# A change to a kernel

A Trainium2 kernel in raw Bass. Each change is traced through the code before it is run; then its result is given, and at the end why.

## The kernel

This version passes the check below. Parts that the changes do not touch are left out, as marked.

~~~python
import concourse.bass as bass
from concourse import mybir
from contextlib import ExitStack
P = 128
EPS = 1e-05
def macaron_kernel(nc, x, context, Wq, Wk, Wv, Wout, bout, gate_w, gate_b, expert_bias, w1, b1, w2, b2, out):
    fp32, f32r, i32, bf16, fp16 = (mybir.dt.float32, mybir.dt.float32r, mybir.dt.int32, mybir.dt.bfloat16,
                                   mybir.dt.float16)
    ALU = mybir.AluOpType
    ACT = mybir.ActivationFunctionType
    AX = mybir.AxisListType
    ds = bass.ds
    N = x.shape[0] * x.shape[1]
    D = x.shape[2]
    T = N // P
    KEYS = context.shape[0] * context.shape[1]
    KC = KEYS // P
    C = context.shape[2]
    H = Wq.shape[1] // D
# ... lines 20 to 26 left out
    G = 4
# ... lines 28 to 33 left out
    R = 12
# ... lines 35 to 44 left out
    slots = nc.dram_tensor("slots", [(E * REGION + EMPTY) * P, ROW], fp32, kind="Internal").ap()
    slot_tiles = slots.rearrange("(j p) w -> p j w", p=P)
    ctx = ExitStack()
    with ctx:
        def sb(name, shape, dt, where=ctx):
            return where.enter_context(nc.sbuf_tensor(name, shape, dt))
# ... lines 51 to 54 left out
        W1H = sb("w1_hi", [P, E, F], fp16)
        W1L = sb("w1_lo", [P, E, F], fp16)
        W2RAW = sb("w2_raw", [P, E, FC, D], fp32)
        W2HL = sb("w2_hi_lo", [P, E, FC, 2, D], fp16)
        XSN = sb("slot_xn", [P, 2, D], fp32)
        XTH = sb("slot_xT_hi", [P, 2, P], fp16)
        XTL = sb("slot_xT_lo", [P, 2, P], fp16)
        PICK = sb("row_picks", [P, E, P], bf16)
        BIAS = sb("bias_planes", [P, F + D], bf16)
        MH = sb("m_hi", [P, H, KEYS], fp16)
        ML = sb("m_lo", [P, H, KEYS], fp16)
        VWH = sb("vw_hi", [P, H, KC, D], fp16)
        VWL = sb("vw_lo", [P, H, KC, D], fp16)
        MRAW = sb("m_raw", [P, H, KEYS], fp32)
        VWRAW = sb("vw_raw", [P, H, KC * D], fp32)
# ... lines 70 to 72 left out
        BEFORE = sb("before", [P, P], bf16)
# ... lines 74 to 104 left out
        SEL = sb("sel", [P, SLOTS, E], fp32)
        ONF = sb("ones_f", [P, 1], fp32)
        NM = sb("neg_max", [P, 4], fp32)
        NMS = sb("neg_max_unscaled", [P, 4], fp32)
        BOUND = sb("bounds", [P, 3], fp32)
        BEXP = sb("bound_exponents", [P, 3], i32)
        BEXF = sb("bound_exponents_f", [P, 3], fp32)
        BSUM = sb("bound_quarters", [P, 2], fp32)
        SCI = sb("scale_bits", [P, 2], i32)
        UNI = sb("unscale_bits", [P, 2], i32)
        SQW = sb("squares_of_ww", [P, 2], bf16)
        SQ2 = sb("squares_of_w2", [P, 3], bf16)
        WMAX = sb("w1_then_w2_largest_column", [P, 2], fp32)
        WEXP = sb("w1_then_w2_exponents", [P, 2], i32)
        WSCE = sb("w1_then_w2_scale_exponents", [P, 2], i32)
        WSCI = sb("w1_then_w2_scale_bits", [P, 2], i32)
        HSC = sb("h_scale", [P, 1], fp32)
        TOTAL = sb("rows_of_experts", [P, E], fp32)
        YUNE = sb("y_unscale_exponent", [P, 1], i32)
        YUNI = sb("y_unscale_bits", [P, 1], i32)
        SU = sb("row_sum", [P, 4], fp32)
        RI = sb("row_inv", [P, 4], fp32)
        with ExitStack() as prep:
            WSQ = sb("w_squares", [P, 8, F], bf16, prep)
            BIAS32 = sb("b1_b2_rows", [P, F + D], fp32, prep)
            WSQ_REST = sb("room_1", [P, 384], fp32, prep)
            GM = sb("gate_w_mean", [E, 2], fp32, prep)
            GB = sb("gate_b", [P, E], fp32, prep)
            EB = sb("expert_bias", [P, E], fp32, prep)
            OHA = sb("onehot_first", [P, T, E], bf16, prep)
            SUMS = sb("onehot_sums", [P, 2, E], bf16, prep)
            LG0 = sb("logits_first", [P, HALF, E], fp32, prep)
            MX0 = sb("row_max_first", [P, HALF], fp32, prep)
            RANK = sb("rank", [P, HALF], fp32, prep)
            RNI = sb("rank_int", [P, 2, HALF], i32, prep)
            LOF = sb("rank_low", [P, T], fp16, prep)
            HIF = sb("rank_high_rows", [P, T], fp32, prep)
            SWT = sb("start_by_tile", [P, T, E], fp32, prep)
            SIDF = sb("first_slot_of_row", [P, T], fp32, prep)
            SIDX = sb("slot_of_row", [P, T], fp16, prep)
            IOT = sb("iota_h", [P, P], fp16, prep)
            VALF = sb("row_number", [P, T], fp32, prep)
            VAL = sb("row_code", [P, T], fp16, prep)
            OHLX = sb("onehot_low_rest", [P, CH, P], fp16, prep)
            ISF = sb("row_of_slot_f", [P, 3, SLOTS], fp32, prep)
            GWR = sb("gate_w", [E, D], fp32, prep)
            BN0 = sb("bn_first", [P, CH, 6], fp32, prep)
            CTX = sb("ctx", [P, KC, C], fp32, prep)
            CM = sb("ctx_mean", [C, 2], fp32, prep)
            CTXT = sb("ctxT", [C, KEYS], fp32, prep)
            CTXK = sb("ctxT_sharp", [C, KEYS], fp32, prep)
# ... lines 156 to 170 stand in the diff
        OHS = [XNB[:, :, :].rearrange("p s q -> p (s q)").bitcast(fp16)[:, c * CH * SLOTS:(c + 1) * CH * SLOTS]
               .rearrange("p (t j) -> p t j", t=CH) for c in range(NCH)]
        WQR, WKR, WVR, WOR = (HEADS[0:n, k, :].rearrange("p (h q) -> p h q", h=H) for k, n in enumerate((P, C, C, P)))
        MSC, VSC = (SCI[:, k:k + 1].bitcast(fp32) for k in range(2))
        MUN, VUN = (UNI[:, k:k + 1].bitcast(fp32) for k in range(2))
        SQUARES = [MH[0:C, 2 * k:2 * k + 2, :].rearrange("c h k -> c (h k)").bitcast(bf16)
                   .rearrange("c (h d) -> c h d", h=H) for k in range(2)]
        WW = ML[0:C, :, :].rearrange("c h k -> c (h k)").bitcast(fp32).rearrange("c (h s d) -> c h s d", h=H, s=2)
        CTXSQ = VWH[0:C, 0, :, :].rearrange("p c d -> p (c d)").bitcast(bf16)
        W2H, W2L = (W2HL[:, :, :, k, :] for k in range(2))
        W1S, W2S = (WSCI[:, k:k + 1].bitcast(fp32) for k in range(2))
        YUN = YUNI[:, :].bitcast(fp32)
        OHL = [XS[:, :, :].rearrange("p r w -> p (r w)").bitcast(fp16)[:, c * CH * P:(c + 1) * CH * P]
               .rearrange("p (t q) -> p t q", t=CH) for c in range(NCH - 1)] + [OHLX[:, :, :]]
        BK = [ctx.enter_context(nc.psum_tensor(f"bank{i}", [P, 512], fp32)) for i in range(8)]
        W2_PARTS = [range(0, 3), range(3, 6), range(6, E)]
        x_in = [sem(f"x_in{k}") for k in range(NCH)]
        gate_in, small_in, bout_in, ctx_in = sem("gate_w_in"), sem("small_in"), sem("bout_in"), sem("ctx_in")
        attw_in = [sem(f"attw_in{k}") for k in range(2)]
        w1_in, w2_in = [sem(f"w1_in{k}") for k in range(E // 2)], [sem(f"w2_in{k}") for k in range(len(W2_PARTS))]
        xs_out = sem("x_stats_out")
        memsets, consts_ready, fill_ready = sem("memsets"), sem("consts_ready"), sem("fill_ready")
        gate_scale_step, gate_ps, gate_ready = sem("gate_bias_and_weights_then_scales"), sem("gate_ps"), sem("gate_ready")
        w1_hi, w1_lo, w2_hi, w2_lo = sem("w1_hi"), sem("w1_lo"), sem("w2_hi"), sem("w2_lo")
        w_squares, w2_squares = sem("w1_b1_squares"), sem("w2_squares")
        w_sums_ps, w_scale_step, s_yhi = sem("w1_b1_w2_sums_ps"), sem("w_scale_step"), sem("y_hi_added")
        totals_kept = sem("totals_kept")
        bias_zero, bias_in, bias_step, bias_scaled = (sem("bias_zero"), sem("bias_in"), sem("bias_planes_step"),
                                                      sem("b1_then_b2_scaled"))
        w2_lo_pool = sem("w2_lo_by_pool")
        head_kept, head_hi = sem("m_then_vw_kept"), sem("m_then_vw_hi")
        ctxT_norms_ps, ctxT_squares, ctx_mean, ctxK_ready = (sem("ctxT_then_norms_ps"), sem("ctxT_then_squares"), sem("ctx_mean_ready"),
                                                    sem("ctxT_sharp_ready"))
        wT_ps, wT_ready, ww_ps, ww_ready = sem("wT_ps"), sem("wT_ready"), sem("ww_ps"), sem("ww_ready")
        m_ps, vw_ps = sem("m_ps"), sem("vw_ps")
        m_lo, vw_lo = sem("m_lo"), sem("vw_scaled_then_lo")
        neg_max_ready = sem("neg_max_unscaled_ready")
        pool_passed = sem("pool_passed")
        x_bn, x_agg, x_ve, x_rstd, x_shift = (sem("x_bn"), sem("x_mean_var"), sem("x_var_eps"), sem("x_rstd"),
                                              sem("x_shift"))
        x_T, xT_kept, x_logits = sem("x_T"), sem("xT_kept"), sem("x_logits")
        pick_step, picked, sums_ready = sem("pick_step"), sem("picked"), sem("sums_ready")
        rank0_ps, rank0_step, low_ready = sem("rank0_ps"), sem("rank0_step"), sem("onehot_low_ready")
        place_step, place_ready, place_ps, islot_ready = (sem("place_step"), sem("place_ready"), sem("place_ps"),
                                                          sem("row_of_slot_ready"))
        packed_ready = sem("packed_row_ready")
        ln_bn, ln_agg, ln_ve, ln_rstd, ln_shift, ln_xn, ln_T = (
            sem(n) for n in ("ln_bn", "ln_agg", "ln_ve", "ln_rstd", "ln_shift", "ln_xn", "ln_T"))
        xn_first = sem("xn_first_half")
        x2_bn, x2_agg, x2_ve, x2_rstd, x2_shift = (sem("x2_bn"), sem("x2_mean_var"), sem("x2_var_eps"),
                                                   sem("x2_rstd"), sem("x2_shift"))
        x2_T, x2T_kept, x2_logits = sem("x2_T"), sem("x2T_kept"), sem("x2_logits")
        onehot_step, onehot_ready, sum_ready = sem("onehot_step"), sem("onehot_ready"), sem("sum_ready")
        rank_ps, ranked, pos_step, pos_ready = sem("rank_ps"), sem("ranked"), sem("pos_step"), sem("pos_ready")
        sorted_rows = [sem(f"sorted_rows{k}") for k in range(2)]
        total_ps = sem("total_ps")
        table_step = [sem(f"table_step{r}") for r in range(2)]
        routed = sem("routed")
        tail_ready, tail_filled = sem("tail_ready"), sem("tail_filled")
        slot_in = [sem(f"slot_in{k}") for k in range(R)]
        x1_out = sem("x1_out")
        pool_moved = [sem(f"slot_gathered_then_scattered{k}") for k in range(R)]
        s_xn, s_xT, s_xhi, s_xlo, s_h, s_hhi, s_hlo, s_y, s_fin = (
            sem(n) for n in
            ("slot_xn_ready", "slot_xT_ps", "slot_xT_hi_ready", "slot_xT_lo_ready", "hT_ps", "hT_hi_ready",
             "hT_lo_ready", "y_ps", "slot_done"))
        x1_in = [sem("x1_first"), sem("x1_rest"), sem("x1_last")]
        xT_hi, xT_lo = sem("xT_hi_ready"), sem("xT_lo_ready")
        scores, neg_max, probs, row_inv, normed = (sem("scores"), sem("neg_max_ready"), sem("probs_ready"),
                                                   sem("row_inv_ready"), sem("probs_normed"))
        pT_ps, pT_hi, pT_lo, av = sem("probsT_ps"), sem("probsT_hi_ready"), sem("probsT_lo_ready"), sem("av_done")
        o_kept, oT_ps, x2_ready = sem("o_kept"), sem("oT_ps"), sem("x2_ready")
# ... lines 243 to 249 stand in the diff
        BEFORE_FFN = H - 2
        LOGITS, RANKS0, RANKS, TOTALS = 0, P, 0, 64
        TOTAL_BANK, PLACE_BANK, RANK_BANK = 1, 0, 7
        EARLY_GROUP = NG - 3
        EARLY = (EARLY_GROUP + 1) * G - (E - 1)
        LATE = SLOTS - EARLY
        BATCHES = [*range(0, EARLY, BATCH), *range(EARLY, SLOTS, BATCH)]
        W1_SUMS, W1_SQUARES = E + 1, E + 1
        W_SUMS_BANK, W1_PLACE, W2_PLACE = 1, slice(F // 2, F), slice(F // 4, F // 4 + 3)
        W1_SQUARES_AT = {0: [0, 1], 1: [2, 3], 2: [4, 5], 3: [6, 7]}
        WEIGHTS_SUMMED, WEIGHTS_SCALED, PICKS_MADE = 2, 7, 5
        CTX_SQUARED, CTX_NORMED, WW_SQUARED = 2, 3, 5
        CTX_SUMMED, WW_SUMMED = 2, 3
        GATE_STEPS, SCALED = 5, 12
        ROW_STEP, STAT_STEP, LOGIT_STEP, RANK_STEP = 1, 2, 4, 7
        SCALES_AT, NORMS = 8, 3 * P
        LEAST_EXP = 77
        M_QUARTERS, V_QUARTERS = 4 * 1 - 14 + 1, 1
        EMPTY_LINKS, EARLY_LINKS = 12, 13
        def router_bank(g, step=0):
            if g < NG - 1:
                return RANK_BANK
            return 5 + step if step <= STAT_STEP else (step - 1) % 2
        def rounds(slot, first=0):
            for n in range(first, UNITS + LAG_AV):
                slot(n)
        def score_bank(u):
            return BK[u % 2] if u < FIRST_UNITS else BK[(6, 0, 1)[(u - FIRST_UNITS) % 3]]
        def turn_bank(job):
            return 4 + job % 2 if job else 1
        def unit(u):
            return 0 <= u < UNITS
        def after(n, s, back):
            g = n // HG - back
            return [g] if n % HG == s and 0 <= g < NG else []
        def ahead(n, s):
            return after(n, s, -1)
        def tiles(step, lags, first=0):
            for m in range(first, SLOTS + lags):
                step(m)
        def wait_rows(eng, r, j):
            eng.wait_ge(s_fin, SLOTS * r + j + 1)
        def h_bank(j):
            return BK[2 + j % 4]
        def live(m, lag):
            return 0 <= m - lag < SLOTS
        def users(k):
            return (SLOTS - 1 - k) // R + 1
        registers = [0]
        def register_of(eng, at, top):
            registers[0] += 1
            reg = eng.alloc_register(f"loaded{registers[0]}")
            eng.reg_load(reg, at)
# ... lines 303 to 328 left out
        def split_at(m, lag):
            k, odd = divmod(m - lag - SPLIT_STEP, 2)
            return [divmod(k, 2)] if not odd and 0 <= k < 2 * H else []
# ... lines 332 to 336 left out
        def _(sp):
# ... lines 338 to 344 left out
            def load_heads(k):
                hs = slice(H // 2 * k, H // 2 * (k + 1))
                sp.dma_start(WQR[:, hs, :], Wq.rearrange("d (h q) -> d h q", h=H)[:, hs, :]).then_inc(attw_in[k], 16)
                sp.dma_start(WKR[:, hs, :], Wk.rearrange("c (h q) -> c h q", h=H)[:, hs, :]).then_inc(attw_in[k], 16)
                sp.dma_start(WVR[:, hs, :], Wv.rearrange("c (h q) -> c h q", h=H)[:, hs, :]).then_inc(attw_in[k], 16)
                sp.dma_start(WOR[:, hs, :], Wout.rearrange("(h p) q -> p h q", h=H)[:, hs, :]).then_inc(attw_in[k], 16)
# ... lines 351 to 412 left out
        def _(pool):
# ... lines 414 to 453 left out
            for c in range(NCH):
                own = slice(CH * c, CH * c + CH)
# ... lines 456 to 478 left out
            def vw_low(h):
# ... lines 480 to 484 left out
                apart(pool, pool_passed)
                pool.tensor_tensor(VWL[:, h, :, :].rearrange("p c d -> p (c d)"), VWRAW[:, h, :],
                                   VWH[:, h, :, :].rearrange("p c d -> p (c d)"), ALU.subtract)\
                    .then_inc(vw_lo, 1)
            def w2_low(e):
                done = 2 * e
                pool.wait_ge(w2_hi, e + 1)
                apart(pool, pool_passed)
                pool.tensor_scalar(W2RAW[:, e, :, :], W2RAW[:, e, :, :], W2S, 1.0, ALU.mult, ALU.mult)\
                    .then_inc(w2_lo_pool, 1)
                pool.wait_ge(w2_lo_pool, done + 1)
                apart(pool, pool_passed)
                pool.tensor_tensor(W2L[:, e, :, :], W2RAW[:, e, :, :], W2H[:, e, :, :], ALU.subtract)\
                    .then_inc(w2_lo_pool, 1)
            LEAD = 8
            for j in range(LEAD):
                gather(j)
            for j in range(SLOTS):
                gather(j + LEAD)
                if j in POOL_LOWS:
                    w2_low(j)
                for h, part in split_at(j + 5, 1):
                    if part == 1:
                        vw_low(h)
                if j == MOMENTS_AT - 4:
                    ln_power(0)
            def x2_power(g):
                own = slice(G * g, G * g + G)
                pool.wait_ge(x2_ve, g + 1)
                apart(pool, pool_passed)
                pool.tensor_tensor(ROWS[:, own, RSTD], ROWS[:, own, RSTD], NHALF[:, 0:G], ALU.pow)\
                    .then_inc(x2_rstd, 1)
            def sort_tile(g, i):
                if i == 0:
                    pool.wait_ge(pos_ready, g + 1)
                    pool.wait_ge(x2_shift, g + 1)
                    apart(pool, pool_passed)
                pool.indirect_dma_start(slots, bass.IndirectOffsetOnAxis(ap=POS[g % 2][:, i:i + 1], axis=0),
                                        ROWS[:, G * g + i, :], None).then_inc(sorted_rows[g % 2], 16)
            def slot(n):
                if n and unit(n - 1):
                    u = n - 1
                    pool.wait_ge(row_inv, u + 1)
                    apart(pool, pool_passed)
                    pool.tensor_scalar(PR[:, u % 4, :], PR[:, u % 4, :], RI[:, u % 4:u % 4 + 1], 2.0 ** P_BITS,
                                       ALU.mult, ALU.mult).then_inc(normed, 1)
                for g in ahead(n, 12):
                    ln_power(g)
                for i in range(G):
                    for g in after(n, 6 + 2 * i, 2):
                        sort_tile(g, i)
# ... lines 536 to 542 stand in the diff
                    x2_power(NG - 1)
                if RANK_STEP < m <= RANK_STEP + G // 2:
                    for i in range(2):
                        sort_tile(NG - 1, 2 * (m - RANK_STEP - 1) + i)
                if live(m, 6):
                    j = m - 6
                    wait_rows(pool, 1, j)
                    apart(pool, pool_passed)
                    pool.indirect_dma_start(
                        out_rows, bass.IndirectOffsetOnAxis(ap=XS[:, j % R, ID:ID + 1].bitcast(i32), axis=0),
                        XS[:, j % R, 0:D], None, bounds_check=N - 1, oob_is_err=False).then_inc(pool_moved[j % R], 16)
            tiles(step, 6)
        @block.scalar
        def _(act):
            act.dma_start(GWR[:, :], gate_w).then_inc(gate_in, 16)
            act.dma_start(GB[:, :], gate_b.partition_broadcast(P)).then_inc(small_in, 16)
            act.dma_start(EB[:, :], expert_bias.partition_broadcast(P)).then_inc(small_in, 16)
            act.dma_start(CTX[:, :, :], context.rearrange("b m c -> (b m) c").rearrange("(k p) c -> p k c", p=P))\
                .then_inc(ctx_in, 16)
            act.wait_ge(bias_zero, 1)
            for k in PLANES:
                act.dma_start(BIAS32[k:k + E, 0:F], b1).then_inc(bias_in, 16)
                act.dma_start(BIAS32[k:k + E, F:F + D], b2).then_inc(bias_in, 16)
            def xT_keep(q):
                act.wait_ge(x_T, q + 1)
                if q >= 2:
                    act.wait_ge(x_logits, q - 1)
                act.activation(XTC[q % 2], BK[XT_BANK[q % 2]][:, :], ACT.Copy).then_inc(xT_kept, 1)
            def wT_evac(h):
                act.wait_ge(wT_ps, h + 1)
                if h:
                    act.wait_ge(ww_ps, h)
                act.activation(WT[:, :], BK[WT_BANK][:, 0:P + 2 * C], ACT.Copy).then_inc(wT_ready, 1)
            def ww_evac(h):
                act.wait_ge(ww_ps, h + 1)
                act.activation(WW[:, h, :, :].rearrange("c s d -> c (s d)"), BK[WW_BANK][0:C, 0:2 * D], ACT.Copy)\
                    .then_inc(ww_ready, 1)
            def keep(h, part):
                act.wait_ge((m_ps, vw_ps)[part], h + 1)
                act.activation((MRAW, VWRAW)[part][:, h, :], BK[(M_BANK, VW_BANK)[part][h]][:, :], ACT.Copy)\
                    .then_inc(head_kept, 1)
            def head_high(h, part):
                act.wait_ge(head_kept, 2 * h + part + 1)
                if h == 0 and part == 0:
                    act.wait_ge(gate_scale_step, SCALED)
                if part == 0:
                    act.activation(MH[:, h, :], MRAW[:, h, :], ACT.Copy, scale=MSC).then_inc(head_hi, 1)
                else:
                    act.activation(VWH[:, h, :, :].rearrange("p c d -> p (c d)"), VWRAW[:, h, :], ACT.Copy, scale=VSC)\
                        .then_inc(head_hi, 1)
            def ww_square(part):
                act.wait_ge(ww_ready, H)
# ... lines 595 to 602 left out
            def w1_square(e):
                act.wait_ge(w1_in[e // 2], 16 * 2)
                square(e, slice(0, P), W1RAW[:, e, :])
            def b1_square():
                act.wait_ge(bias_in, 16 * 2 * len(PLANES))
                square(E, slice(0, E), BIAS32[0:E, 0:F])
# ... lines 609 to 614 left out
            def bias_high(k):
                own = slice(PLANES[k], P)
# ... lines 617 to 639 left out
            act.activation(MRAW[:, H - 1, :], BK[VW_BANK[0]][:, :], ACT.Square, accum_out=BOUND[:, 2:3])\
# ... lines 641 to 643 left out
            def head(h):
                keep(h, 0)
                keep(h, 1)
                if h + 1 < H:
                    ww_evac(h + 1)
                if h + 2 < H:
# ... lines 650 to 687 left out
                        j = m - 2
                        act.wait_ge(s_h, SLOTS * r + j + 1)
                        if j >= 3:
                            act.wait_ge(s_y, SLOTS * r + j - 2)
                        act.activation(HTH[:, j % 3, :], h_bank(j)[:, :], ACT.Relu).then_inc(s_hhi, 1)
                    if live(m, 0):
                        act.wait_ge(s_xT, SLOTS * r + m + 1)
                        if m >= 2:
                            act.wait_ge(s_h, SLOTS * r + m - 1)
                        act.activation(XTH[:, m % 2, :], BK[m % 2][:, 0:P], ACT.Copy, scale=2.0 ** SX_BITS)\
                            .then_inc(s_xhi, 1)
                    if live(m, -1):
                        slot_norm(m + 1)
                    if r == 0 and m == 0:
                        w2_high(1)
                    if r == 1 and m == STAT_STEP + 1:
                        x2T_evac(NG - 1)
                    if r == 0 and m < 2:
                        head(BEFORE_FFN + m)
                    if r == 0 and m in (2, 3):
                        ww_square(m - 2)
                    if r == 0 and m in W2_HIGHS:
                        for e in W2_HIGHS[m]:
                            w2_high(e)
                    if r == 0:
                        for h, part in split_at(m, 0):
                            head_high(h, part)
                    if r == 0 and m == NORM_AT:
                        ln_norm(0, range(G // 2, G))
                    if r == 0 and m == KEEP_AT:
                        ln_keep(0, turn_bank(0))
                    if r == 0 and m > SCORES_AT:
                        slot(m - SCORES_AT - 1)
                slot_norm(0)
                if r == 0:
                    w2_high(0)
                step(0)
                if r == 1:
                    o_evac(NG - 1)
                tiles(step, 5, 1)
            def slot(n):
                if unit(n):
                    act.wait_ge(neg_max, n + 1)
                    act.activation(NMS[:, n % 4:n % 4 + 1], NM[:, n % 4:n % 4 + 1], ACT.Copy, scale=MUN)\
                        .then_inc(neg_max_ready, 1)
                    act.wait_ge(neg_max_ready, n + 1)
                    if n >= 4:
                        act.wait_ge(pT_ps, n - 3)
                    act.activation(PR[:, n % 4, :], score_bank(n)[:, :], ACT.Exp, bias=NMS[:, n % 4:n % 4 + 1],
                                   scale=MUN, accum_out=SU[:, n % 4:n % 4 + 1]).then_inc(probs, 1)
# ... lines 738 to 746 stand in the diff
                    for g in ahead(n, 14 + i):
# ... lines 748 to 754 stand in the diff
            def o_evac(g):
                if g == 0:
                    act.wait_ge(bout_in, 16)
                act.wait_ge(av, HG * (g + 1))
                if g:
                    act.wait_ge(x2_logits, g)
                act.activation(XNT[:, :], BK[4 + g % 2][:, :], ACT.Identity, bias=BO[:, 0:1], scale=VUN)\
                    .then_inc(o_kept, 1)
            def x2T_evac(g):
                act.wait_ge(x2_T, g + 1)
                act.wait_ge(oT_ps, g + 1)
                act.activation(XNT[:, :], BK[router_bank(g, STAT_STEP)][:, :], ACT.Copy).then_inc(x2T_kept, 1)
            experts(0)
            rounds(slot, SLOTS + 4 - SCORES_AT)
            experts(1)
        @block.vector
        def _(dve):
            v = nc.vector
            def x_stats(c):
                dve.wait_ge(x_in[c], 16)
                if c:
                    dve.wait_ge(x_agg, c)
                for i in range(CH):
                    last = v.bn_stats(BN0[:, i, :], ROWS[:, CH * c + i, 0:D])
                last.then_inc(x_bn, 1)
            def x_moments(c):
                dve.wait_ge(x_bn, c + 1)
                for i in range(CH):
                    last = v.bn_aggr(ROWS[:, CH * c + i, SHIFT:SHIFT + 2], BN0[:, i, :])
                last.then_inc(x_agg, 1)
                dve.wait_ge(x_agg, c + 1)
                own = ROWS[:, CH * c:CH * c + CH, RSTD]
                v.tensor_scalar(own, own, EPS, None, ALU.add).then_inc(x_ve, 1)
            def shift_of(rows_):
                return v.scalar_tensor_tensor(out=ROWS[:, rows_, SHIFT], in0=ROWS[:, rows_, SHIFT], scalar=-1.0,
                                              in1=ROWS[:, rows_, RSTD], op0=ALU.mult, op1=ALU.mult)
            def x_shift_of(c):
                dve.wait_ge(x_rstd, c + 1)
                shift_of(slice(CH * c, CH * c + CH)).then_inc(x_shift, 1)
            def gate_weights():
                dve.wait_ge(gate_in, 16)
                v.tensor_reduce(GM[:, 0:1], GWR[:, :], AX.X, ALU.add).then_inc(gate_scale_step, 1)
                dve.wait_ge(gate_scale_step, 1)
                v.tensor_scalar(GM[:, 1:2], GM[:, 0:1], -1.0 / D, None, ALU.mult).then_inc(gate_scale_step, 1)
                dve.wait_ge(gate_scale_step, 2)
                v.tensor_scalar(GWR[:, :], GWR[:, :], GM[:, 1:2], 1.0, ALU.add, ALU.mult).then_inc(gate_scale_step, 1)
            def gate_biases():
                dve.wait_ge(small_in, 32)
                v.tensor_tensor(GBEB[:, :], GB[:, :], EB[:, :], ALU.add).then_inc(gate_scale_step, 1)
                dve.wait_ge(consts_ready, 4)
# ... lines 805 to 807 left out
            def pick_rows(hf):
                own = slice(HALF * hf, HALF * hf + HALF)
# ... lines 810 to 833 left out
            def split_ranks(hf):
                own = slice(HALF * hf, HALF * hf + HALF)
# ... lines 836 to 891 left out
            def slot_onehots(c):
                own = slice(CH * c, CH * c + CH)
# ... lines 894 to 921 left out
            def blocks(first, n, i, after_):
                step, count = table_step[1], table_count[1]
                own = slice(first, first + n)
# ... lines 925 to 995 left out
            def bias_rest(k):
                own = slice(PLANES[k], P)
# ... lines 998 to 1101 left out
            def experts(r):
                def step(m):
# ... lines 1104 to 1149 left out
                    if r == 0 and m == KEEP_AT:
                        xT_low(0, turn_bank(0), slice(0, G * P))
# ... lines 1152 to 1193 left out
            def x2_shift_of(g):
                dve.wait_ge(x2_rstd, g + 1)
                shift_of(slice(G * g, G * g + G)).then_inc(x2_shift, 1)
# ... lines 1197 to 1201 left out
                k = g % 2
                mine = OH[k]
                for i in steps:
                    if i == 0:
                        dve.wait_ge(x2_logits, g + 1)
                        dve.wait_ge(x2_rstd, g + 1)
                    elif i < 7:
                        dve.wait_ge(onehot_step, CHAIN * g + i)
                    if i == 0:
                        v.tensor_tensor(lg, BK[router_bank(g, LOGIT_STEP)][:, 0:G * E].rearrange("p (t e) -> p t e", e=E),
                                        over(ROWS[:, G * g:G * g + G, RSTD]), ALU.mult).then_inc(onehot_step, 1)
                    elif i == 1:
                        v.tensor_tensor(lg, lg, bias(GBEB), ALU.add).then_inc(onehot_step, 1)
                    elif i == 2:
                        v.tensor_reduce(MX[:, :], lg, AX.X, ALU.max).then_inc(onehot_step, 1)
                    elif i == 3:
                        v.tensor_tensor(lg, lg, over(MX[:, :]), ALU.is_ge).then_inc(onehot_step, 1)
                    elif i == 4:
                        v.tensor_tensor(lg, lg, bias(PREF), ALU.mult).then_inc(onehot_step, 1)
                    elif i == 5:
                        v.tensor_reduce(MX[:, :], lg, AX.X, ALU.max).then_inc(onehot_step, 1)
                    elif i == 6:
                        v.tensor_tensor(mine[:, :, 1:1 + G].rearrange("p e t -> p t e"), lg, over(MX[:, :]),
                                        ALU.is_equal).then_inc(onehot_ready, 1)
                    elif i == 7:
                        dve.wait_ge(onehot_ready, g + 1)
                        with nc.allow_low_precision(reason="whole numbers up to T are exact"):
                            v.tensor_reduce(OH[1 - k][:, :, 0], mine[:, :, :], AX.X, ALU.add)\
                                .then_inc(sum_ready, 1)
            def positions(g, steps):
                k = g % 2
                for i in steps:
                    if i == 0:
                        dve.wait_ge(rank_ps, g + 1)
                        counted = BK[router_bank(g, RANK_STEP)][:, RANKS:RANKS + E * G]                            .rearrange("p (e t) -> p e t", e=E)
                        v.tensor_tensor(WRK[:, :, :], counted, OH[k][:, :, 1:1 + G], ALU.mult).then_inc(ranked, 1)
                    elif i == 1:
                        dve.wait_ge(ranked, g + 1)
                        v.tensor_reduce(POSF[:, :], WRK[:, :, :].rearrange("p e t -> p t e"), AX.X, ALU.add)\
                            .then_inc(pos_step, 1)
                    else:
                        dve.wait_ge(pos_step, g + 1)
                        if g >= 2:
                            dve.wait_ge(sorted_rows[k], 16 * G * (g // 2))
                        v.tensor_copy(POS[k][:, :], POSF[:, :]).then_inc(pos_ready, 1)
            def slot(n):
                if unit(n):
                    dve.wait_ge(scores, n + 1)
                    v.tensor_reduce(NM[:, n % 4:n % 4 + 1], score_bank(n)[:, :], AX.X, ALU.max, negate=True)\
                        .then_inc(neg_max, 1)
# ... lines 1252 to 1258 stand in the diff
                    u = n - 1
                    dve.wait_ge(probs, u + 1)
                    v.reciprocal(RI[:, u % 4:u % 4 + 1], SU[:, u % 4:u % 4 + 1]).then_inc(row_inv, 1)
                for i in range(G):
                    for g in ahead(n, 7 + i):
                        if n == 7:
                            dve.wait_ge(x1_in[1], 16 * (NG - 2))
                        if g == NG - 1 and i == 0:
                            dve.wait_ge(x1_in[2], 16)
                        ln_stats(g, [i])
                for g in ahead(n, 11):
                    ln_moments(g)
                for g in ahead(n, 13):
                    ln_shift_of(g)
                for half in range(2):
                    for g in ahead(n, 21 + half):
                        xT_low(g, turn_bank(g), slice(half * 2 * P, (half + 1) * 2 * P))
                for i in range(G):
                    for g in after(n, 15 + i, 1):
                        new_row(g, i)
                    for g in after(n, 23 + i, 1):
                        x2_stats(g, i)
                for g in after(n, 27, 1):
                    x2_moments(g)
                for g in after(n, 30, 1):
                    x2_shift_of(g)
                for i in range(3):
                    for g in after(n, 29 + i, 1):
                        onehot(g, range(3 * i, min(3 * i + 3, 8)))
                    for g in after(n, 3 + i, 2):
                        positions(g, [i])
                for i in range(14):
                    for g in after(n, 6 + i, 2):
                        if g == EARLY_GROUP:
                            early_table(i)
            experts(0)
            rounds(slot, SLOTS + 5 - SCORES_AT)
            dve.wait_ge(routed, 2)
            experts(1)
        @block.tensor
        def _(pe):
            def x_transposes(q):
                pe.wait_ge(x_in[q // 2], 16)
                if q >= 2:
                    pe.wait_ge(xT_kept, q - 1)
                for i in range(G):
                    last = pe.transpose(BK[XT_BANK[q % 2]][:, i * P:(i + 1) * P], ROWS[:, G * q + i, 0:D], IDN[:, :])
                last.then_inc(x_T, 1)
            def keep_clock(bank=WW_BANK):
                pe.matmul(BK[bank][:, 2 * D:4 * D].rearrange("p (a q) -> p a q", a=2), ONES[:, :],
                          ONES[:, :].unsqueeze(1).to_broadcast([P, 2, P]), start=True, stop=True)
            def x_gate(q):
                pe.wait_ge(xT_kept, q + 1)
                out_ = BK[LOGIT_BANK[q // G]]
                for i in range(G):
                    at = LOGITS + (G * (q % G) + i) * E
                    last = pe.matmul(out_[:, at:at + E], XTC[q % 2][:, i * P:(i + 1) * P], GWT[:, :],
# ... lines 1316 to 1348 left out
            def three(out_, wh, wl, mh, ml, start, stop):
                pe.matmul(out_, wh, mh, start=start, stop=False)
                pe.matmul(out_, wh, ml, start=False, stop=False)
                return pe.matmul(out_, wl, mh, start=False, stop=stop)
# ... lines 1353 to 1357 left out
            def experts(r):
                loaded = {}
                def step(m):
# ... lines 1361 to 1368 left out
                    if r == 0 and m == 3:
                        pe.wait_ge(wT_ready, H)
                        pe.wait_ge(ww_ready, H)
                    if r == 0 and m == 4:
                        pe.wait_ge(head_kept, 2 * H)
# ... lines 1374 to 1377 left out
                    if live(m, 1) and m - 1 in BATCHES:
                        some = slice(m - 1, min([b for b in BATCHES if b > m - 1] + [SLOTS]))
                        loaded.update(zip(range(some.start, some.stop), experts_of(pe, some)))
                    if live(m, 4):
# ... lines 1382 to 1394 left out
                        for c in range(FC):
                            own = slice(c * P, (c + 1) * P)
# ... lines 1397 to 1407 left out
                    if live(m, 1):
# ... lines 1409 to 1418 left out
                        for c in range(FC):
                            own = slice(c * P, (c + 1) * P)
                            h_ = h_bank(j)[:, own].unsqueeze(1)
                            pe.matmul(h_, BIAS[:, own], PICK[:, ds(e1, 1), :], start=True, stop=False)
                            last = three(h_, W1H[:, ds(e1, 1), own], W1L[:, ds(e1, 1), own],
# ... lines 1424 to 1476 left out
            for q in range(2, 2 * NCH):
# ... lines 1478 to 1480 left out
                if q == 4:
                    pe.wait_ge(ctx_in, 16)
                    for c in range(KC):
                        last = pe.transpose(BK[M_BANK[0]][0:C, c * P:(c + 1) * P], CTX[:, c, :], IDN[:, :])
                    last.then_inc(ctxT_norms_ps, 1)
            def head_transposes(h):
                if h % (H // 2) == 0:
                    pe.wait_ge(attw_in[2 * h // H], 16 * 4)
# ... lines 1489 to 1500 left out
            def head_products(h):
# ... lines 1502 to 1507 left out
                for c in range(KC):
# ... lines 1509 to 1511 left out
            def head_rest(h):
                head_products(h)
                if h + 1 < H:
                    head_weights(h + 1)
                if h + 2 < H:
# ... lines 1517 to 1530 left out
                    .then_inc(w_sums_ps, 1)
            head_transposes(0)
            pe.wait_ge(ctxT_squares, CTX_SQUARED)
            pe.matmul(BK[VW_BANK[0]][:, :], ONES[0:C, :], CTXSQ, start=True, stop=True).then_inc(ctxT_norms_ps, 1)
            for _ in range(4):
                keep_clock(XT_BANK[0])
            head_weights(0)
            head_transposes(1)
            ranks0(0)
            for _ in range(6):
                keep_clock(XT_BANK[0])
            ranks0(1)
            totals0()
            pe.wait_ge(ctxK_ready, 1)
            for h in range(BEFORE_FFN):
                if h == 1:
                    pe.wait_ge(rank0_step, 6)
                head_rest(h)
                if h == 1:
                    slot_rows(0)
                if h == 2:
                    slot_rows(1)
                if h == 3:
                    slot_rows(2)
                    slot_rows(3)
                    w2_sum()
                    for k in range(W1_SUMS):
                        column_sums(k)
            def slot(n):
                if unit(n):
                    u = n
                    g, h, i = u // HG, (u // G) % H, u % G
                    if u == 0:
                        pe.wait_ge(s_xlo, SLOTS)
                        pe.wait_ge(m_lo, H)
                        pe.wait_ge(vw_lo, 2 * H)
                    if u % HG == 0:
                        pe.wait_ge(xT_lo, g + 1)
                    if u == FIRST_UNITS:
                        pe.wait_ge(s_fin, SLOTS)
                    if u >= 2:
                        pe.wait_ge(probs, u - 1 if u < FIRST_UNITS else u - 2)
                    cols = slice(i * P, (i + 1) * P)
                    three(score_bank(u)[:, :], AXH[:, g % 2, cols], AXL[:, g % 2, cols], MH[:, h, :], ML[:, h, :],
                          True, True).then_inc(scores, 1)
                if unit(n - LAG_AV):
                    u = n - LAG_AV
                    g, h, c = u // HG, (u // G) % H, u % G
                    hh = u // G
                    if c == 0:
# ... lines 1581 to 1588 stand in the diff
                    if u >= 2:
                        pe.wait_ge(pT_lo, u - 1)
                    for c in range(KC):
                        last = pe.transpose(BK[2 + u % 2][:, c * P:(c + 1) * P], PR[:, u % 4, c * P:(c + 1) * P],
                                            IDN[:, :])
                    last.then_inc(pT_ps, 1)
                for g in ahead(n, 19):
                    pe.wait_ge(xT_lo, g)
                    if g >= 2:
                        pe.wait_ge(o_kept, g - 1)
                    xn_transposes(g, turn_bank(g))
                for g in after(n, 14, 1):
                    o_transposes(g)
                for g in after(n, 20, 1):
                    x2_transposes(g)
                for g in after(n, 24, 1):
                    x2_gate(g)
                for g in after(n, 1, 2):
                    ranks(g)
                for g in after(n, 5, 2):
                    if g == EARLY_GROUP:
                        pe.wait_ge(sum_ready, g + 1)
                        pe.matmul(BK[RANK_BANK][:, TOTALS:TOTALS + E], ONES[:, :], OH[1 - g % 2][:, :, 0],
                                  start=True, stop=True).then_inc(total_ps, 1)
            def o_transposes(g):
                pe.wait_ge(o_kept, g + 1)
                if g:
                    pe.wait_ge(ranked, g)
                if g == NG - 2:
                    pe.wait_ge(table_step[1], 1)
                for i in range(G):
                    last = pe.transpose(BK[router_bank(g, ROW_STEP)][:, i * D:(i + 1) * D],
                                        XNT[:, i * P:(i + 1) * P], IDN[:, :])
                last.then_inc(oT_ps, 1)
            def x2_transposes(g):
                pe.wait_ge(x2_ready, G * g + G)
                for i in range(G):
                    last = pe.transpose(BK[router_bank(g, STAT_STEP)][:, i * P:(i + 1) * P], ROWS[:, G * g + i, 0:D],
                                        IDN[:, :])
                last.then_inc(x2_T, 1)
            def x2_gate(g):
                pe.wait_ge(x2T_kept, g + 1)
                for i in range(G):
                    last = pe.matmul(BK[router_bank(g, LOGIT_STEP)][:, i * E:(i + 1) * E],
                                     XNT[:, i * P:(i + 1) * P], GWT[:, :],
                                     start=True, stop=True)
                last.then_inc(x2_logits, 1)
            def ranks(g):
                pe.wait_ge(onehot_ready, g + 1)
                if g:
# ... lines 1639 to 1653 left out
            for n in range(SLOTS + 4 - SCORES_AT, UNITS + LAG_AV - G):
# ... lines 1655 to 1657 left out
            for n in range(UNITS + LAG_AV - G, UNITS + LAG_AV):
# ... lines 1659 to 1678 left out
~~~

## The check

Each version is built for the chip and then run in the instruction-level simulator with its race detector on. The run must end, and the outputs must be finite and agree with the reference within bounds. A version can fail by a data race, a semaphore race, a deadlock, NaN or inf, wrong values, a read of memory that it has not written, or a refusal by the build. The simulator fills memory that was never written with NaN and refuses most reads of bytes that still belong to an earlier tile. The race detector takes semaphore waits and drains, with what follows from them, as order. Queue order serves between TensorE's matmuls and transposes, except in the row-tile case below; on another engine it does not order a compute instruction's write after an earlier compute instruction's read, whatever the distance. It also counts as data races, when nothing orders them, two engines on one PSUM bank and 32-partition quadrant, reads included; two matmuls from different row tiles of one tiling mode into one bank and quadrant; and two Pool instructions in which different Q7 cores both read or both write the same 16 partitions, the cores being counted from each operand's start partition. A wait on an engine's compute instruction covers its earlier compute instructions. Most reads of SBUF or PSUM bytes last written under another tensor's name are refused, padding included.

## Change 1, to the kernel above

~~~diff
--- before.py
+++ after.py
@@ -156,15 +156,15 @@
             WT = sb("wqT_wkT_wvT", [P, P + 2 * C], fp32, prep)
             HEADS = sb("wq_wk_wv_wout", [P, 4, H * D], fp32, prep)
         with ExitStack() as ffn:
-            ATT_PLACE = sb("room_2", [P, 7168], fp32, ffn)
+            ATT_PLACE = sb("room_2", [P, 9216], fp32, ffn)
             HTH = sb("hT_hi", [P, 3, FC * P], fp16, ffn)
             HTL = sb("hT_lo", [P, 3, FC * P], fp16, ffn)
         with ExitStack() as att:
             AXH = sb("xT_hi", [P, 2, G * P], fp16, att)
             AXL = sb("xT_lo", [P, 2, G * P], fp16, att)
             PR = sb("probs", [P, 4, KEYS], fp32, att)
-            PTH = sb("probsT_hi", [P, 2, KC, G * P], fp16, att)
-            PTL = sb("probsT_lo", [P, 2, KC, G * P], fp16, att)
+            PTH = sb("probsT_hi", [P, 3, KC, G * P], fp16, att)
+            PTL = sb("probsT_lo", [P, 3, KC, G * P], fp16, att)
         XN = XNB[:, 0, :].rearrange("p (g d) -> p g d", g=G)
         XNT = XNB[:, 1, :]
         XTC = [XNB[:, k, :] for k in range(2)]
@@ -243,7 +243,7 @@
         block = ctx.enter_context(nc.Block())
         HG = H * G
         UNITS = NG * HG
-        LAG_T, LAG_AV = 3, 8
+        LAG_T, LAG_AV = 3, 9
         XT_BANK, LOGIT_BANK, WT_BANK, WW_BANK = [0, 1], [2, 3], 4, 5
         M_BANK = [6, 3, 6, 3, 6, 3, 6, 6]
         VW_BANK = [7, 2, 7, 2, 7, 2, 7, 7]
@@ -536,7 +536,7 @@
                 for g in after(n, 28, 1):
                     x2_power(g)
             rounds(slot)
-            for i in range(1, G):
+            for i in range((LAG_AV - 5) // 2, G):
                 sort_tile(NG - 2, i)
             def step(m):
                 if m == STAT_STEP:
@@ -738,9 +738,9 @@
                 if unit(n - LAG_T):
                     u = n - LAG_T
                     act.wait_ge(pT_ps, u + 1)
-                    if u % G == 0 and u // G >= 2:
-                        act.wait_ge(av, G * (u // G) - G)
-                    act.activation(PTH[:, (u // G) % 2, :, (u % G) * P:(u % G + 1) * P],
+                    if u % G == 0 and u // G >= 3:
+                        act.wait_ge(av, G * (u // G) - 2 * G)
+                    act.activation(PTH[:, (u // G) % 3, :, (u % G) * P:(u % G + 1) * P],
                                    BK[2 + u % 2][:, :].rearrange("p (c q) -> p c q", c=KC), ACT.Copy)\
                         .then_inc(pT_hi, 1)
                 for i in range(G):
@@ -748,7 +748,7 @@
                         ln_norm(g, [i])
                 for g in ahead(n, 20):
                     ln_keep(g, turn_bank(g))
-                for g in after(n, 8, 1):
+                for g in after(n, 9, 1):
                     o_evac(g)
                 for g in after(n, 22, 1):
                     x2T_evac(g)
@@ -1252,7 +1252,7 @@
                 if unit(n - LAG_T - 1):
                     u = n - LAG_T - 1
                     dve.wait_ge(pT_hi, u + 1)
-                    at = (slice(None), (u // G) % 2, slice(None), slice((u % G) * P, (u % G + 1) * P))
+                    at = (slice(None), (u // G) % 3, slice(None), slice((u % G) * P, (u % G + 1) * P))
                     v.tensor_tensor(PTL[at], BK[2 + u % 2][:, :].rearrange("p (c q) -> p c q", c=KC),
                                     PTH[at], ALU.subtract).then_inc(pT_lo, 1)
                 if unit(n - 1):
@@ -1581,8 +1581,8 @@
                         pe.wait_ge(pT_lo, G * hh + G)
                         if h == 0 and g >= 2:
                             pe.wait_ge(o_kept, g - 1)
-                    three(BK[4 + g % 2][:, :], VWH[:, h, c, :], VWL[:, h, c, :], PTH[:, hh % 2, c, :],
-                          PTL[:, hh % 2, c, :], h == 0 and c == 0, h == H - 1 and c == KC - 1).then_inc(av, 1)
+                    three(BK[4 + g % 2][:, :], VWH[:, h, c, :], VWL[:, h, c, :], PTH[:, hh % 3, c, :],
+                          PTL[:, hh % 3, c, :], h == 0 and c == 0, h == H - 1 and c == KC - 1).then_inc(av, 1)
                 if unit(n - LAG_T):
                     u = n - LAG_T
                     pe.wait_ge(normed, u + 1)
~~~

### Trace

1. Hunks in order.
- Space: `room_2` goes from 7168 to 9216 fp32. `PTH` and `PTL` go from 2 to 3 buffers. `HTH`/`HTL`, allocated after `room_2`, move up.
- `LAG_AV` 8 to 9: `rounds` on Pool, ACT and DVE, the PE ranges, and the slot in which `av` is incremented.
- Pool tail: the first explicit `sort_tile(NG - 2, i)` becomes i = (9-5)//2 = 2.
- ACT: `PTH` index mod 3, `av` threshold G*hh - 2G, starting from hh = 3.
- ACT: `o_evac` goes from residue 8 to 9.
- DVE: `PTL` index mod 3.
- PE: the AV operands' index mod 3.

2. Sizes from printed lines. G = 4, and eight `M_BANK` entries give H = 8, so HG = 32. The c loop over `u % G` together with `KC` points to KC = 4 and KEYS = 512. `att` is then AXH 2048 + AXL 2048 + PR 8192 + PTH 3·4·512·2 = 12288 + PTL 12288 = 36864 bytes per partition. `room_2` is 9216·4 = 36864. The old sum was 28672 = 7168·4. So HTH and HTL still start exactly where `att` ends, and the second expert pass shares no bytes with the attention buffers.

3. Does the shifted HTH/HTL land on prep data still in use? Both stacks follow `prep` at the same base. With F = 512, D = 128, T = 32 (inferred), the prep tensors before HEADS come to about 25 to 26 KB, and HEADS takes 4·1024·4 = 16384. HTH/HTL move from 28672..34816 to 36864..43008, so they now cover the end of `WVR`, most or all of `WOR`, and perhaps a little beyond prep. `WOR` is the sensitive one, as the left-out `head_weights` very probably reads it directly, with h = 7 coming from `head_rest(6)` inside the FFN.

4. First HTH write: ACT at m = 2, `HTH[:, j % 3, :]`, j = 0. On ACT itself, `head(BEFORE_FFN + m)` at m = 0 is head(6), which calls `ww_evac(7)` with `act.wait_ge(ww_ps, h + 1)`, value 8. So ACT has waited for the last head's WW product before it reaches m = 2. A wait on a PE instruction covers earlier PE ones, the transposes of WV included. HTL is written on DVE after HTH, which it must subtract. The weight DMAs precede those PE reads through `attw_in`. No unordered overwrite appears here; other HEADS readers, if any, stand in left-out lines.

5. PTH's third buffer and the moved PTL cover 12288..36864: late prep tensors, CTXT/CTXK, WT and most of HEADS. Their first write is after `pT_ps`, which PE raises after unit 0, itself after `m_lo` at H and `vw_lo` at 2H. All head products are therefore complete. AXH, AXL and PR keep their offsets.

6. Reuse of PTH. Buffer hh % 3 was last used by hh-3, whose final AV is number 4(hh-3)+4 = 4hh-8. The wait is `act.wait_ge(av, G * (u // G) - 2 * G)` = 4hh-8, exact. First trip: hh = 3, u = 12, n = 15 waits av 4, done by AV units 0..3 at slots 9..12. For hh = 0, 1, 2 the buffers are fresh. Middle: hh = 20, n = 83 waits av 72, unit 71 at slot 80. Last: hh = UNITS/4 - 1 uses the same arithmetic. PTL is written on DVE after `pT_hi` u+1, so it inherits the order.

7. Would lag 9 stall? The old threshold 4hh-4 at n = 4hh+3 would have needed unit 4hh-5, issued at slot 4hh+4 under lag 9: a cycle, since transposes follow. The new threshold needs only slot 4hh. PE's own wait at c == 0, `pT_lo` ≥ 4hh+4, falls at slot 4hh+9, while DVE produces it at slot 4hh+7. No cycle.

8. Are all reads mod 3? ACT writes with (u // G) % 3, DVE with (u // G) % 3, and PE reads PTH and PTL with hh % 3 where `hh = u // G`. Group 1 begins at hh = 8, buffer 2, on all three. The operands keep their shapes and fp16 dtype.

9. `o_evac(g)` waits `av` 32(g+1). Unit 32g+31 is issued on PE at slot 32(g+1)+8. ACT does the evacuation at residue 9, so its earlier instructions of slot 8 are past. PE consumes it at residue 14 after `pe.wait_ge(o_kept, g + 1)`. XNT's old readers are covered by `x2_logits`.

10. The evacuation count at the end: rounds now run to UNITS+8, whose residue is 8. Residue 9 with n // HG = NG is never reached, so `o_evac(NG-1)` still runs once, in `experts(1)`. Had it stayed at 8 it would have run twice.

11. Pool tail: `after(n, 6 + 2i, 2)` for g = NG-2 now fires at UNITS+6 (i = 0) and UNITS+8 (i = 1). The explicit loop does i = 2, 3. Each tile is sorted once, so `sorted_rows` totals are unchanged. Nothing else printed fires at residue 8: `early_table` at n // HG = NG would need g = NG-3, but gets NG-2.

12. PSUM: AV of group g opens bank 4+g%2 at slot 32g+9, one later than before. Its old contents are guarded by `o_kept` g-1 and, for the turn, by `xT_lo` g+1 at the group's first unit. Transposes use 2 and 3, scores 6, 0, 1. No new pair of engines meets on a bank.

13. PE tail: the last range starts at UNITS+5 and holds exactly the AVs of the final hh, as UNITS+4 did under lag 8. The last transposes, at UNITS+2, still come before. What else its left-out body does is not shown.

14. Space: `ffn` now ends at 36864 + 6144 = 43008, against prep at roughly 41 to 43 KB. Growth of the peak is therefore at most about 2 KB. Several permanent tensors are in left-out lines, so the total cannot be formed. The Trainium skill's SBUF page gives about 208 KiB usable, and the printed tensors do not show an overflow.

15. Weighing: no fault is certain on the printed lines. The riskiest new access is HTH/HTL over `WOR`, closed by `act.wait_ge(ww_ps, h + 1)` in `ww_evac(7)` ahead of the first Relu. Next is PTH reuse, closed by the exact `av` threshold. Remaining doubt is the unseen space total and the PE tail. The forecast is that the version should pass.

Verdict before the run: it passes the check (chance of passing: 86 in 100).

### Result

The version passed the check. It also gave the right result on a Trainium2 chip.

## Why change 1 passed

A near version failed with a data race:

~~~text
RaceCondition: Single-core race (core 0)
WRITE(slots) without proper synchronization with prior op WRITE(slots) that updates sorted_rows0 to 224, but this WRITE only waited on sorted_rows0 >= 192. Both are SDMA packets (numbered per (queue, engine) ring, over the whole run, in the order their producers registered them): prior is packet #64 on SWDGE queue 0 (qPoolDynamic) engine 0; current is packet #65 on SWDGE queue 0 (qPoolDynamic) engine 0: same ring (engine 0), but no packet from #64 up to (not including) #65 carries DMB or WB, and a bit on the later packet itself orders nothing before it. Remedy: DMB or WB on the earlier packet  [cut]
[cut]
~~~

From that version to this one:

~~~diff
--- before.py
+++ after.py
@@ -537,5 +537,5 @@
                     x2_power(g)
             rounds(slot)
-            for i in range(1, G):
+            for i in range((LAG_AV - 5) // 2, G):
                 sort_tile(NG - 2, i)
             def step(m):
~~~

The change could most easily have broken in Pool's tail, because `rounds` runs one slot longer at lag 9. `for g in after(n, 6 + 2 * i, 2): sort_tile(g, i)` now fires for group `NG - 2` at slots UNITS+6 (i = 0) and UNITS+8 (i = 1). `for i in range((LAG_AV - 5) // 2, G)` starts at 2, so each tile of that group is scattered once.

The near version keeps `range(1, G)` and scatters tile 1 twice, through the same `POS` column and so to the same rows of `slots`. The message fits. `positions` waits `16 * G * (g // 2)`, and 192 makes g = 6. Tile 0 then brings `sorted_rows0` to 208 and tile 1 to 224, the prior write. The second scatter of tile 1, likely the current write, has only the 192 behind it.

The deciding rule is in the message, and the skill's DMA page agrees: two DMAs that write the same bytes are not ordered by sharing one ring. At lag 8 the last slot was UNITS+7, so starting at 1 was right.

The attention buffers hold as well. The `av` wait of 4hh-8 names exactly the last reader of buffer hh % 3. The near version on a chip: not run.

The trace in hindsight. The forecast was right. Step 11 decided it: the loop reaches i = 1 at UNITS+8, so the tail must begin at 2.

Step 7 is false in "a cycle, since transposes follow". With the old threshold, ACT at slot 4hh+3 would need AV unit 4hh-5. PE issues that at slot 4hh+4 before that slot's transposes, and its scores there need `probs` only up to unit 4hh+2 at most, which ACT made by slot 4hh+2. That is a stall, not a cycle. The step's finding on the new threshold stands.

Step 5 misstates a range. All of `PTH` together with `PTL` covers 12288..36864; the third buffer of `PTH` (20480..24576) and the moved `PTL` (24576..36864) cover only 20480..36864. Its argument on order does not depend on this.

Steps 3 and 4 rest partly on left-out PE code and inferred shapes, step 13 on a left-out tail, and step 14 on an unformed total. The pass settles the space doubt, and the others for the simulator.

To carry over. When a pipeline lag lengthens a loop, recount which delayed actions now fire inside it and start the hand-written tail after them. An indirect scatter issued twice to the same rows with no semaphore wait or explicit drain between is an unordered write even on one queue.
